# A change to a kernel

A Trainium2 kernel in raw Bass. Each change is traced through the code before it is run; then its result is given, and at the end why.

## The inputs

From the reference program:

~~~python
kernel_name = 'mk_flamingo_gated_d1_seqx_r4_356c52'
~~~

The reference program's inputs, by name, type and shape:

~~~text
x: float32 [32, 128, 512]
ctx_2048: float32 [32, 128, 512]
g_xattn: float32 [1]
g_ffn: float32 [1]
L0_xattn_q_w: float32 [512, 512]
L0_xattn_q_b: float32 [512]
L0_xattn_k_w: float32 [512, 512]
L0_xattn_k_b: float32 [512]
L0_xattn_v_w: float32 [512, 512]
L0_xattn_v_b: float32 [512]
L0_xattn_k_img_w: float32 [512, 512]
L0_xattn_k_img_b: float32 [512]
L0_xattn_v_img_w: float32 [512, 512]
L0_xattn_v_img_b: float32 [512]
L0_xattn_o_w: float32 [512, 512]
L0_xattn_o_b: float32 [512]
L0_xattn_norm_q_w: float32 [512]
L0_xattn_norm_k_w: float32 [512]
L0_xattn_norm_k_img_w: float32 [512]
L0_ffn_W_fc: float32 [2048, 512]
L0_ffn_W_proj: float32 [512, 2048]
~~~

## The kernel

This version passes the check below. Parts that the changes do not touch are left out, as marked.

~~~python
from contextlib import ExitStack
import concourse.bass as bass
from concourse import mybir
F32 = mybir.dt.float32
F16 = mybir.dt.float16
BF16 = mybir.dt.bfloat16
ALU = mybir.AluOpType
ACT = mybir.ActivationFunctionType
AX = mybir.AxisListType
P = 128
LN_EPS = 1e-5
QK_EPS = 1e-6
# ... lines 13 to 24 left out
def gated_cross_attention_kernel(nc, x, ctx_t, gains, wq_t, wk_t, wv_t, wo_t, q_b, k_b, o_b, norm_q, norm_k, v_b,
                                 w_fc_t, w_proj_t, out):
    NT = x.shape[0]
    D = x.shape[2]
    C = D // P
    HID = w_fc_t.shape[2]
    M = HID // P
    HD = 32
    H = D // HD
    J = 4
    NG = NT // J
    R = 2 * P
    UP = 4
    LAG = 4
    NU = HID * D // (P * 512)
    HALVES = 11
    TD = 3
    TABS = 4
    TAHEAD = 3
    PR = 3
    assert C == 4 and M == 4 * UP and H == 16 and NT % J == 0
    stack = ExitStack()
    with stack:
        def sb(name, shape, dt=F32):
            return stack.enter_context(nc.sbuf_tensor(name, shape, dt))
        def sem(name):
            return stack.enter_context(nc.semaphore(name))
        def sems(name, n):
            return [sem(f"{name}{i}") for i in range(n)]
        score_pair = stack.enter_context(nc.psum_tensor("score_pair", [P, 1024], F32))
        score_ps = [score_pair[:, 0:512], score_pair[:, 512:1024]]
        score_ps += [stack.enter_context(nc.psum_tensor(f"score_ps{i}", [P, 512], F32)) for i in (2, 3)]
        k_ps, q_ps, v_ps = score_ps[0:3]
        up_pair = stack.enter_context(nc.psum_tensor("up_pair", [P, 1024], F32))
        up_ps, up_b = up_pair[:, 0:512], up_pair[:, 512:1024]
        mix_pair = stack.enter_context(nc.psum_tensor("mix_pair", [P, 1024], F32))
        mix_ps, tr_a = mix_pair[:, 0:512], mix_pair[:, 512:1024]
        o_ps = tr_a
        fc_ps = mix_ps[:, 512 - 8 * NU:512]
        pv_ps = [bank[:, 0:8 * (HD + 1)].rearrange("p (b u d) -> p b u d", b=2, d=HD + 1) for bank in (mix_ps, tr_a)]
# ... lines 65 to 76 left out
        w_hi = [sb(f"w{n}_hi", [P, C, D], F16) for n in "qkvo"]
        w_lo = [sb(f"w{n}_lo", [P, C, D], F16) for n in "qkvo"]
# ... lines 79 to 83 left out
        w2 = sb("w2", [P, M, D], BF16)
        qb_sb = sb("qb_sb", [P, D])
        kb_sb = sb("kb_sb", [P, D])
        qk_norm = sb("qk_norm", [P, D])
        o_const = sb("o_const", [P, D])
# ... lines 89 to 103 left out
        x_sb = [sb(f"x_sb{i}", [P, D]) for i in range(4)]
        ctx_sb = [sb(f"ctx_sb{i}", [P, D]) for i in range(2)]
# ... lines 106 to 109 left out
        xn = sb("xn", [P, D])
        x_rows = sb("x_rows", [P, 2, D], F16)
        xt = sb("xt", [P, 2, D], F16)
# ... lines 113 to 121 left out
        ct_hi = sb("ct_hi", [P, D], F16)
        ct_lo = sb("ct_lo", [P, D], F16)
        q_raw = sb("q_raw", [P, D])
        k_raw = sb("k_raw", [P, D])
        square_out = sb("square_out", [P, D], BF16)
# ... lines 127 to 132 left out
        k_weighted = sb("k_weighted", [P, D])
        q_rows = sb("q_rows", [P, 2, D], F16)
        k_rows = sb("k_rows", [P, 2, D], F16)
        qt = sb("qt", [P, 2, D], F16)
        kt = sb("kt", [P, 2, D], F16)
# ... lines 138 to 147 left out
        at_rows = sb("at_rows", [P, 2, D], F16)
        at = sb("at", [P, 2, D], F16)
        at_hi, at_lo = at[:, 0, :], at[:, 1, :]
        x1 = [sb(f"x1_{j}", [P, D]) for j in range(LAG)]
# ... lines 152 to 155 left out
        x1n = sb("x1n", [P, D])
        x1_rows = sb("x1_rows", [P, 2, D], F16)
# ... lines 158 to 163 left out
        h_gain = sb("h_gain", [P, 2])
        out_sb = [sb(f"out_sb{i}", [P, D]) for i in range(2)]
        big = sb("big", [P, 4 * C * 512])
        stage = [big[:, s * 2048:(s + 1) * 2048] for s in range(4)]
        ht_hi, ht_lo = ([big[:, o + 4096 * i:o + 4096 * i + 2048].bitcast(F16) for i in range(2)] for o in (0, 2048))
        abs_w = [sb(f"abs_w{i}", [P, 1024], BF16) for i in range(TABS)]
        t_scale = [out_sb[0][:, :].bitcast(BF16), sb("t_scale1", [P, 1024], BF16), out_sb[1][:, :].bitcast(BF16)]
        pv_lo = t_scale[1][:, :].bitcast(F32).rearrange("p (i b u d) -> p i b u d", i=2, b=2, u=4)
        hh_parts = abs_w[0][:, 0:3 * R].rearrange("p (n r) -> p n r", n=3)
        vb_wide = x1[0][:, :].rearrange("p (c k) -> p c k", c=C)
        ob_in = x1[1]
        nk_in = x1[2]
# ... lines 176 to 196 left out
        out_free = sems("out_free", 2)
# ... lines 198 to 225 left out
        up_done, relu_ready, hhi_ready, h_ready, hlo_ready, hh_ready, hsum_ready = (
            sem(n) for n in ("up_done", "relu_ready", "hhi_ready", "h_ready", "hlo_ready", "hh_ready", "hsum_ready"))
        hms_ready, hrms_ready, hgain_ready = (sem(n) for n in ("hms_ready", "hrms_ready", "hgain_ready"))
        hss_done = sem("hss_done")
        ones_b_ready, hpart_ready = sem("ones_b_ready"), sems("hpart_ready", 4)
        down_done, out_ready = (sem(n) for n in ("down_done", "out_ready"))
# ... lines 232 to 235 left out
        def piece(t, f):
            return UP * t - 2 * UP + f
# ... lines 238 to 241 left out
        def ternary_place(p):
            if p < NU // 2:
                return w1[:, p // 2, p % 2 * 1024:(p % 2 + 1) * 1024]
            return w2[:, 2 * p - NU:2 * p - NU + 2, :].rearrange("p m d -> p (m d)")
# ... lines 246 to 248 left out
        def _(sp):
            def load_x(t, b):
                need(sp, x1_ready, t - 3)
                sp.dma_start(x_sb[b][:, :], x[bass.ds(t, 1), :, :]).then_inc(x_in[b], 16)
            def load_context(t, par):
                if t == 2:
                    sp.wait_ge(ctx_part_ready, 1)
                    sp.wait_ge(k_done, 1)
                    sp.wait_ge(v_done, 1)
                need(sp, clo_ready, t - 2)
                sp.dma_start(ctx_sb[par][:, :], ctx_t[bass.ds(t, 1), :, :]).then_inc(ctx_in[par], 16)
            def load_weight(s, w):
                sp.dma_start(stage[s], w).then_inc(stage_in[s], 16)
            def load_small(dst, src, done):
                sp.dma_start(dst[:, :], src).then_inc(done, 16)
            def load_ternary(b):
                if b < 4:
                    sp.wait_ge(w_lo_ready[b], 1)
                    sp.wait_ge((q_done, k_done, v_done, wov_done)[b], 1)
                else:
                    sp.wait_ge(abs_ready, 2 * (b - 2) + 2)
                    sp.wait_ge(sign_ready, 2 * (b - 2) + 2)
                s = ternary_stage(b)[0]
                src = w_fc_t[:, b, :] if b < 4 else w_proj_t[:, (b - 4) * 4:(b - 3) * 4, :]
                sp.dma_start(stage[s], src).then_inc(stage_in[s], 16)
            def chunks(tile):
                return tile[:, :, :].rearrange("p s (c n) -> p (s c) n", c=C)
            def flat(rows):
                return rows[:, :, :].rearrange("p s d -> p (s d)")
            def transpose_x(t):
                sp.wait_ge(xlo_ready, t)
                sp.wait_ge(q_done, t)
                sp.dma_start_transpose(chunks(xt), flat(x_rows)).then_inc(xt_in, 16)
            def transpose_q(t):
                sp.wait_ge(qlo_ready, t + 1)
                need(sp, s_done, t)
                sp.dma_start_transpose(chunks(qt), flat(q_rows)).then_inc(qt_in, 16)
            def transpose_k(t):
                sp.wait_ge(klo_ready, t + 1)
                need(sp, s_done, t)
                sp.dma_start_transpose(chunks(kt), flat(k_rows)).then_inc(kt_in, 16)
            def transpose_x1(t):
                sp.wait_ge(flo_ready, t + 1)
                need(sp, up_done, 2 * UP * (t // 2 - 1))
                sp.dma_start_transpose(ft[t // 2 % 2][:, :, t % 2 * P:(t % 2 + 1) * P], flat(x1_rows)).then_inc(ft_in, 16)
            def transpose_p(t, b):
                n = 4 * t + b
                sp.wait_ge(plo_ready, n + 1)
                if b == 0:
                    need(sp, alo_ready, t)
                else:
                    need(sp, pv_done, n - 3)
                sp.dma_start_transpose(chunks(pt[b]), flat(p_rows[n % PR])).then_inc(pt_in[b], 16)
            def transpose_at(t):
                sp.wait_ge(alo_ready, t + 1)
                need(sp, o_done, t)
                sp.dma_start_transpose(chunks(at), flat(at_rows)).then_inc(at_in, 16)
# ... lines 306 to 311 stand in the diff
                    transpose_p(t, b)
                transpose_x1(t - 1)
                store(NT - LAG - 2, (NT - 2) % LAG)
                transpose_at(t)
                store(NT - LAG - 1, (NT - 1) % LAG)
                transpose_x1(t)
            def slot(t):
                s = t - 1
                if t < NT:
                    transpose_p(t, 0)
                    transpose_p(t, 1)
                    transpose_p(t, 2)
                if t + 3 < NT:
                    load_context(t + 3, (t + 3) % 2)
                if t < NT:
                    transpose_p(t, 3)
                if t + 1 < NT:
                    transpose_k(t + 1)
                    transpose_q(t + 1)
                if t < NT:
                    transpose_at(t)
                if t + 3 < NT:
                    load_x(t + 3, (t + 3) % 4)
                if t + 2 < NT:
                    transpose_x(t + 2)
                if s >= 0 and t >= 3:
                    transpose_x1(s)
                if s >= LAG:
                    store(s - LAG, s % LAG)
            load_x(0, 0)
            load_context(0, 0)
            load_weight(0, wq_t)
            load_x(1, 1)
# ... lines 345 to 401 left out
            load_x(6, 2)
            transpose_p(3, 2)
            transpose_p(3, 3)
            load_ternary(7)
            transpose_k(4)
            transpose_q(4)
            transpose_at(3)
            transpose_p(4, 0)
            transpose_x(5)
            transpose_x1(2)
            transpose_p(4, 1)
            load_context(7, 1)
            transpose_p(4, 2)
            transpose_p(4, 3)
            load_context(6, 0)
            transpose_q(5)
            transpose_at(4)
            transpose_k(5)
            load_x(7, 3)
            transpose_x1(3)
            transpose_x(6)
            transpose_p(5, 0)
            transpose_p(5, 1)
            transpose_p(5, 2)
            transpose_p(5, 3)
            transpose_k(6)
            transpose_q(6)
            transpose_at(5)
            load_x(8, 0)
            transpose_x1(4)
            store(0, 0)
            load_context(8, 0)
            transpose_x(7)
# ... lines 435 to 444 stand in the diff
                pe.wait_ge(consts_ready, 5)
                pe.wait_ge(xn_ready, 1)
                for c in range(C):
                    last = nc.tensor.transpose(tr_a[:, c * P:(c + 1) * P], xn[:, c * P:(c + 1) * P], ident[:, :])
                last.then_inc(xt_done, 1)
            def project(dst, hi, lo, w, done):
                for c in range(C):
                    col = slice(c * P, (c + 1) * P)
                    nc.tensor.matmul(dst[:, :], hi[:, col], w_hi[w][:, c, :], start=(c == 0), stop=False)
                    nc.tensor.matmul(dst[:, :], hi[:, col], w_lo[w][:, c, :], start=False, stop=False)
                    last = nc.tensor.matmul(dst[:, :], lo[:, col], w_hi[w][:, c, :], start=False, stop=(c == C - 1))
                last.then_inc(done, 1)
            def project_first(dst, rows, w, done):
                pe.wait_ge(stage_in[w], 16)
                for c in range(C):
                    last = nc.tensor.matmul(dst[:, :], rows[:, c * P:(c + 1) * P], stage[w][:, c * D:(c + 1) * D],
                                            start=(c == 0), stop=(c == C - 1))
                last.then_inc(done, 1)
            def first_query():
                pe.wait_ge(xt_first_ready, 1)
                project_first(q_ps, xt_first, 0, q_done)
            def first_key():
                pe.wait_ge(ctx_in[0], 16)
                project_first(k_ps, ctx_sb[0], 1, k_done)
            def first_value():
                pe.wait_ge(ctx_in[0], 16)
                project_first(v_ps, ctx_sb[0], 2, v_done)
            def spread(dst, column, done, eye=ident):
                nc.tensor.matmul(dst[:, 0:P], column.to_broadcast([P, P]), eye[:, :], start=True, stop=True).then_inc(done, 1)
            def ffn_up(g, j, f, dst, banks=2):
                t, i, n = J * g + j, (j // 2 + 1) % 2, UP * (j % 2) + f
                if n == 0:
                    pe.wait_ge(ft_in, 16 * t)
                need(pe, relu_ready, piece(t, f) - banks + 1)
                if piece(t, f) == 0:
                    pe.wait_ge(tern_ready, NU // 2)
                    pe.wait_ge(raw_ready, HALVES)
                if t == J and f == 0:
                    pe.wait_ge(tscale_ready, 2 * NU)
                if f == 1 and j % 2 == 0 and g < NG:
                    need(pe, hms_ready, pairs_before(g, j))
                for u in range(2):
                    m = 2 * n + u
                    half = slice(u * R, (u + 1) * R)
                    for c in range(C):
                        w = w1[:, c, m * P:(m + 1) * P]
# ... lines 491 to 497 stand in the diff
                for m in blocks:
                    if t % 2 == 0 and m % 2 == 0:
                        pe.wait_ge(hlo_ready, UP * (t - t % 2) + m // 2 + 1)
# ... lines 501 to 508 stand in the diff
                pe.wait_ge(hsum_ready, 2 * UP * (t // 2 + 1))
                pe.wait_ge(relu_ready, UP * (t + 2))
                for i in range(2):
                    nc.tensor.matmul(up_ps[:, i:i + 1], hh_sum[:, i * P:(i + 1) * P], ones_col[:, :], start=True,
                                     stop=True).then_inc(hss_done, 1)
            def square_sums_split(t):
                if t == 2:
                    pe.wait_ge(ones_b_ready, 1)
                pe.wait_ge(hpart_ready[3], t // 2)
                pe.wait_ge(relu_ready, UP * (t + 2))
                for i in range(2):
                    for n in range(3):
                        last = nc.tensor.matmul(up_ps[:, i:i + 1], hh_parts[:, n, i * P:(i + 1) * P], ones_b[:, 0:1],
                                                start=(n == 0), stop=(n == 2))
                    last.then_inc(hss_done, 1)
            def group_sum(n, dst):
                nc.tensor.matmul(dst, group_mean[:, :], abs_w[n // 2 % TABS][:, n % 2 * 512:(n % 2 + 1) * 512], start=True,
                                 stop=True).then_inc(gsum_done, 1)
            def ternary_pair(p, t=0):
                if p == 0:
                    pe.wait_ge(ctx_top_ready, 2)
                pe.wait_ge(abs_ready, p + 1)
                need(pe, raw_ready, p)
                group_sum(2 * p, up_ps)
                group_sum(2 * p + 1, up_b)
                if p < NU // 2:
                    need(pe, attn_ready, 2 * t - 1)
                    for k in range(8):
                        last = nc.tensor.matmul(fc_ps[:, 16 * p + 2 * k:16 * p + 2 * k + 2], abs_w[p % TABS][:, k * P:(k + 1) * P],
                                                group_mean[:, 0:P:GROUP], start=True, stop=True)
                    last.then_inc(fc_cols, 1)
            def ternary_half(n):
# ... lines 541 to 543 left out
            def scores(t):
# ... lines 545 to 551 left out
                for u in range(4):
                    col = slice(u * P, (u + 1) * P)
                    for n, (q, k) in enumerate(((qt_hi, kt_hi), (qt_hi, kt_lo), (qt_lo, kt_hi))):
                        for b in range(4):
                            row = slice(b * HD, (b + 1) * HD)
                            last = nc.tensor.matmul(score_ps[b][:, col], q[row, col], k[row, col], start=(n == 0),
                                                    stop=(n == 2))
                last.then_inc(s_done, 1)
            def values(t):
                need(pe, x1_ready, t)
                need(pe, out_ready, t - LAG)
                if t == 0:
                    pe.wait_ge(attn_set, 2)
                    pe.wait_ge(setup_dve, 1)
                if t == 2:
                    pe.wait_ge(fc_top_ready, 1)
                for b in range(4):
                    pe.wait_ge(pt_in[b], 16 * t + 16)
                    for u in range(4):
                        h = 4 * u + b
                        q = slice(u * P, (u + 1) * P)
                        dst = pv_ps[b // 2][:, b % 2, u, :]
                        nc.tensor.matmul(dst, pt[b][:, 0, q], v_hi[:, h, :], start=True, stop=False)
                        nc.tensor.matmul(dst, pt[b][:, 0, q], v_lo[:, h, :], start=False, stop=False)
                        last = nc.tensor.matmul(dst, pt[b][:, 1, q], v_hi[:, h, :], start=False, stop=True)
                    last.then_inc(pv_done, 1)
            def wide_values(t):
                need(pe, x1_ready, t)
                need(pe, out_ready, t - LAG)
                for b in range(4):
# ... lines 582 to 586 left out
                    for u in range(4):
                        h = 4 * u + b
                        q = slice(u * P, (u + 1) * P)
                        dst = wide_ps[b // 2][:, b % 2, u, :]
                        nc.tensor.matmul(dst, pt[b][:, 0, q], v_both[:, h, :], start=True, stop=False)
                        last = nc.tensor.matmul(dst[:, 0:HD + 1], pt[b][:, 1, q], v_hi[:, h, :], start=False, stop=True)
                    last.then_inc(pv_done, 1)
            def project_out(t):
                if t == 0:
                    pe.wait_ge(w_lo_ready[3], 1)
                pe.wait_ge(ctx_top_ready, min(NT, t + 3))
                pe.wait_ge(at_in, 16 * t + 16)
                project(o_ps, at_hi, at_lo, 3, o_done)
            def spread_context(t, dst):
# ... lines 601 to 605 left out
                spread(dst, ctx_part[:, :], ctx_spread, ident_b)
            def spread_fc_top():
                pe.wait_ge(fc_top_part, 1)
                spread(mix_ps, fc_top[:, :], fc_top_spread)
            def spread_weight(s, dst):
# ... lines 611 to 615 left out
                spread(dst, w_top[:, s:s + 1], w_top_spread)
            def constant_row():
# ... lines 618 to 620 left out
                for c in range(C):
                    last = nc.tensor.matmul(tr_a[:, :], vb_wide[:, c, :], stage[3][:, c * D:(c + 1) * D], start=(c == 0),
                                            stop=(c == C - 1))
                last.then_inc(wov_done, 1)
            def next_keys(t):
# ... lines 626 to 629 left out
                project(k_ps, ct_hi, ct_lo, 1, k_done)
# ... lines 631 to 641 left out
            def next_context(t):
                pe.wait_ge(attn_ready, 2 * t + 2)
                pe.wait_ge(ctx_part_ready, t + 3)
                spread(tr_a, ctx_part[:, :], ctx_spread, ident_b)
            def warm(n, t=0):
                pe.wait_ge(w_hi_ready, 1)
                need(pe, attn_ready, 2 * t - 1)
                for _ in range(n):
                    nc.tensor.matmul(mix_ps[:, 0:384], group_mean[:, :], warm_rows, start=True, stop=True)
            def slot(t):
                s = t - 1
                g, j = s // J, s % J
                more = not last_slot(t)
                scores(t)
                ffn_down(s - LAG, range(4, 12), mix_ps)
                project_out(s)
                ffn_up(g, j, 0, up_b)
                ffn_down(s - LAG, range(12, 15), mix_ps)
                if more:
                    next_keys(t)
                ffn_down(s - LAG, range(15, 16), mix_ps)
                if s % 2 == 0:
                    square_sums_split(s - LAG)
                if more:
                    next_queries(t)
                    ffn_up(g, j, 1, up_ps)
                    next_values(t)
                wide_values(t)
                ffn_up(g, j, 2, up_b)
                if more:
                    ffn_up(g, j, 3, up_ps)
                if t + 2 < NT:
                    next_context(t)
                ffn_down(s + 1 - LAG, range(0, 4 if more else 16), mix_ps)
            def closing_slot():
                t, s, g = NT - 1, NT - 2, NG - 1
                scores(t)
                ffn_down(s - LAG, range(4, 12), mix_ps)
                project_out(s)
                ffn_down(s - LAG, range(12, 15), mix_ps)
                ffn_up(g, 2, 0, up_b)
                square_sums(s - LAG)
                ffn_down(s - LAG, range(15, 16), mix_ps)
# ... lines 685 to 702 stand in the diff
            first_rows()
            spread_weight(0, up_b)
            spread_weight(1, up_b)
            first_query()
            first_key()
            spread_weight(2, up_b)
            spread_weight(3, up_ps)
            spread_context(1, up_ps[:, P:2 * P])
            first_value()
            scores(0)
            constant_row()
            ternary_pair(0)
            next_keys(0)
            next_queries(0)
            next_values(0)
            values(0)
            warm(5, 1)
            next_context(0)
            ternary_pair(1, 1)
            ternary_pair(2, 1)
            warm(5, 1)
            ternary_pair(3, 1)
            warm(4, 1)
            scores(1)
            ternary_pair(4, 1)
            project_out(0)
            next_keys(1)
            next_queries(1)
            values(1)
            ternary_pair(5, 2)
            next_context(1)
            next_values(1)
            ternary_pair(6, 2)
            ternary_pair(7, 2)
            scores(2)
            project_out(1)
# ... lines 739 to 743 left out
            values(2)
# ... lines 745 to 751 left out
            project_out(2)
# ... lines 753 to 761 left out
            values(3)
# ... lines 763 to 772 left out
            project_out(3)
            ternary_half(27)
            next_keys(4)
            ternary_half(28)
            ffn_up(0, 3, 1, up_ps, 1)
            next_queries(4)
            next_values(4)
            values(4)
            ternary_half(29)
            ffn_up(0, 3, 2, up_ps, 1)
            ffn_down(0, range(0, 4), mix_ps)
            next_context(4)
            ternary_half(30)
            ffn_up(0, 3, 3, up_ps, 1)
            ternary_half(31)
            ffn_down(0, range(4, 12), mix_ps)
            scores(5)
            project_out(4)
            ffn_up(1, 0, 0, up_b)
            square_sums(0)
            ffn_up(1, 0, 1, up_ps)
            next_keys(5)
            next_queries(5)
            ffn_down(0, range(12, 15), mix_ps)
            ffn_down(0, range(15, 16), mix_ps)
            ffn_up(1, 0, 2, up_b)
            next_values(5)
            values(5)
            ffn_up(1, 0, 3, up_ps)
            next_context(5)
            ffn_down(1, range(0, 4), mix_ps)
            for t in range(6, NT - 1):
                slot(t)
            closing_slot()
            last_piece(0)
            ffn_down(NT - LAG, range(8, 12), k_ps)
# ... lines 809 to 825 stand in the diff
                nc.scalar.activation(dst, src, ACT.Copy, scale=scale).then_inc(done, 1)
            def x_first():
                act.wait_ge(xt_done, 1)
                copy_hi(xt_first, tr_a[:, :], xt_first_ready)
            def x_hi(t):
                act.wait_ge(xn_ready, t + 1)
                need(act, xt_in, 16 * (t - 1))
                copy_hi(x_rows[:, 0, :], xn[:, :], xhi_ready)
            def q_hi(t):
                act.wait_ge(qrms_ready, t + 1)
                need(act, qt_in, 16 * t)
                nc.scalar.activation(q_rows[:, 0, :], q_raw[:, :], ACT.Identity, scale=q_rms[:, :]).then_inc(qhi_ready, 1)
            def k_hi(t):
                act.wait_ge(kw_ready, t + 1)
                act.wait_ge(krms_ready, t + 1)
                need(act, kt_in, 16 * t)
                nc.scalar.activation(k_rows[:, 0, :], k_weighted[:, :], ACT.Identity,
                                     scale=k_rms[:, :]).then_inc(khi_ready, 1)
            def context_hi(t, par):
                act.wait_ge(ctx_scale_ready, t + 1)
                need(act, v_done, t)
                nc.scalar.activation(ct_hi[:, :], ctx_sb[par][:, :], ACT.Identity,
                                     scale=ctx_scale[:, :]).then_inc(chi_ready, 1)
            def square_sum(t, raw, raw_ready, total, done, other, others):
                act.wait_ge(raw_ready, t + 1)
                need(act, done, t)
                need(act, other, others)
                nc.scalar.activation(square_out[:, :], raw[:, :], ACT.Square,
                                     accum_out=total[:, :]).then_inc(done, 1)
            def v_hi_of(t):
                act.wait_ge(v_done, t + 1)
                need(act, pv_done, 4 * t)
# ... lines 858 to 863 left out
            def relu(g, j, f, src):
# ... lines 865 to 870 left out
                nc.scalar.activation(h_sb[k % 3][:, :], src[:, :], ACT.Relu, scale=relu_scale[:, :]).then_inc(relu_ready, 1)
            def halves(g, j, f):
                k, n = piece(J * g + j, f), UP * (j % 2) + f
                act.wait_ge(relu_ready, k + 1)
                nc.scalar.activation(ht_hi[(j // 2 + 1) % 2][:, n * 512:(n + 1) * 512], h_sb[k % 3][:, :],
# ... lines 876 to 881 left out
            def squares(g, j, f):
                k, n = piece(J * g + j, f), UP * (j % 2) + f
                act.wait_ge(h_ready, k + 1)
                if n == 0:
                    need(act, hss_done, 2 * pairs_before(g, j))
                    dst = hh_sum
                else:
                    need(act, hsum_ready, 2 * UP * pairs_before(g, j) + max(0, n - 2))
                    dst = hh_sb[f % 2]
                nc.scalar.activation(dst[:, :], h_sb[k % 3][:, :], ACT.Square).then_inc(hh_ready, 1)
# ... lines 892 to 915 left out
            def exps(t, b):
# ... lines 917 to 919 left out
                for u in range(4):
                    rows = score_ps[b][:, u * P:(u + 1) * P]
                    last = nc.scalar.activation(rows, rows, ACT.Exp, scale=exp_scale[:, :],
                                                bias=exp_bias[:, 4 * b + u:4 * b + u + 1])
                last.then_inc(exp_ready, 1)
            def probs_hi(t, b):
# ... lines 926 to 929 left out
                copy_hi(p_rows[n % PR][:, 0, :], score_ps[b][:, :], phi_ready)
# ... lines 931 to 999 left out
            def closing_slot():
                t, s, g = NT - 1, NT - 2, NG - 1
# ... lines 1002 to 1234 left out
            for j in range(2):
                for f in range(UP):
                    relu(NG, j, f, score_ps[1 + (UP * j + f) % 3])
                    halves(NG, j, f)
                    squares(NG, j, f)
        @block.vector
        def _(dve):
            def sub_lo(dst, src, hi, hi_ready, n, done):
                dve.wait_ge(hi_ready, n)
                nc.vector.tensor_tensor(dst, src, hi, ALU.subtract).then_inc(done, 1)
            def row_stats(src, raw, mv, pair, done, n):
# ... lines 1246 to 1252 left out
                nc.vector.tensor_scalar(pair[:, 1:2], mv[:, 1:2], LN_EPS, X_SCALE ** -2, ALU.add,
# ... lines 1254 to 1263 left out
            def context_top(t, spread=tr_a):
# ... lines 1265 to 1301 left out
            def context_lo(t, par):
                dve.wait_ge(chi_ready, t)
                dve.wait_ge(ctx_scale_ready, t + 1)
                need(dve, v_done, t)
                nc.vector.scalar_tensor_tensor(out=ct_lo[:, :], in0=ctx_sb[par][:, :], scalar=ctx_scale[:, :],
                                               in1=ct_hi[:, :], op0=ALU.mult, op1=ALU.subtract).then_inc(clo_ready, 1)
            def q_out(t):
                dve.wait_ge(q_done, t + 1)
                if t == 0:
                    dve.wait_ge(qb_in_ready, 16)
                need(dve, qlo_ready, t)
                nc.vector.scalar_tensor_tensor(out=q_raw[:, :], in0=q_ps[:, :],
                                               scalar=q_unscale[:, :] if t else 1.0 / X_SCALE, in1=qb_sb[:, :],
                                               op0=ALU.mult, op1=ALU.add).then_inc(qraw_ready, 1)
            def k_out(t):
                dve.wait_ge(k_done, t + 1)
                if t == 0:
                    dve.wait_ge(kb_in_ready, 16)
                need(dve, klo_ready, t)
                nc.vector.scalar_tensor_tensor(out=k_raw[:, :], in0=k_ps[:, :],
                                               scalar=k_unscale[:, :] if t else 1.0, in1=kb_sb[:, :],
                                               op0=ALU.mult, op1=ALU.add).then_inc(kraw_ready, 1)
            def v_lo_of(t):
                dve.wait_ge(vhi_ready, t + 1)
                if t == 0:
                    dve.wait_ge(v_scale_ready, 1)
                need(dve, pv_done, 4 * t)
                nc.vector.scalar_tensor_tensor(out=v_lo[:, :, 0:HD], in0=v_ps[:, :].rearrange("p (h d) -> p h d", d=HD),
                                               scalar=V_SCALE if t else v_scale_first[:, :], in1=v_hi[:, :, 0:HD], op0=ALU.mult,
                                               op1=ALU.subtract).then_inc(vlo_ready, 1)
            def ffn_out(g, j, src):
                dve.wait_ge(down_done, J * g + j - LAG + 1)
                dve.wait_ge(hgain_ready, pairs_before(g, j))
# ... lines 1335 to 1340 stand in the diff
                nc.vector.tensor_scalar(h_ms[:, :], up_ps[:, 0:2], ms_scale[:, :], FFN_EPS, ALU.mult,
                                        ALU.add).then_inc(hms_ready, 1)
            def hidden_split(t):
                if t == 2:
                    dve.wait_ge(tern_ready, NU)
                dve.wait_ge(hsum_ready, 2 * UP * (t // 2 + 1))
                need(dve, hss_done, t if t > 2 else 0)
                nc.vector.tensor_copy(hh_parts[:, 0, :], hh_sum[:, 0:R]).then_inc(hpart_ready[0], 1)
                dve.wait_ge(hpart_ready[0], t // 2)
                nc.vector.tensor_tensor(hh_sum[:, 0:R], hh_sum[:, 0:R], hh_parts[:, 0, :],
                                        ALU.subtract).then_inc(hpart_ready[1], 1)
                dve.wait_ge(hpart_ready[1], t // 2)
                nc.vector.tensor_copy(hh_parts[:, 1, :], hh_sum[:, 0:R]).then_inc(hpart_ready[2], 1)
                dve.wait_ge(hpart_ready[2], t // 2)
                nc.vector.tensor_tensor(hh_parts[:, 2, :], hh_sum[:, 0:R], hh_parts[:, 1, :],
                                        ALU.subtract).then_inc(hpart_ready[3], 1)
            def ternary_mask(p):
                dve.wait_ge(tscale_ready, 2 * p + 2)
                if p < NU // 2:
                    dve.wait_ge(fc_cols, p + 1)
                nc.vector.tensor_tensor(abs_w[p % TABS][:, :], abs_w[p % TABS][:, :], t_scale[p % TD][:, :],
                                        ALU.is_gt).then_inc(tmask_ready, 1)
            def ternary_clip(p):
                dve.wait_ge(raw_ready, p + 1)
                nc.vector.tensor_scalar(t_scale[p % TD][:, :], t_scale[p % TD][:, :], TERNARY_CLIP, None,
                                        ALU.max).then_inc(tscale_ready, 2)
            def ternary_half(n):
                p = n // 2
                dve.wait_ge(gsum_done, n + 1)
                need(dve, tsigned_ready, p - TD + 1)
                need(dve, tmask_ready, p - TD + 1)
                nc.vector.tensor_scalar(t_scale[p % TD][:, n % 2 * 512:(n % 2 + 1) * 512], up_b, TERNARY_CLIP, None,
                                        ALU.max).then_inc(tscale_ready, 1)
# ... lines 1374 to 1384 left out
            def score_top(t, b):
                n, heads = 4 * t + b, slice(4 * b, 4 * b + 4)
# ... lines 1387 to 1390 left out
                nc.vector.tensor_reduce(m_top[:, heads], score_ps[b][:, :].rearrange("p (u k) -> p u k", k=P), AX.X,
# ... lines 1392 to 1394 left out
                nc.vector.tensor_scalar(exp_bias[:, heads], m_top[:, heads], minus_scale[:, :], LOG_P_SCALE, ALU.mult,
                                        ALU.add).then_inc(bias_ready, 1)
            def probs_lo(t, b):
# ... lines 1398 to 1401 left out
                sub_lo(rows[:, 1, :], score_ps[b][:, :], rows[:, 0, :], phi_ready, n + 1, plo_ready)
            def x1_out(t, j):
                dve.wait_ge(o_done, t + 1)
                dve.wait_ge(xb_ready, t + 1)
                need(dve, out_ready, t - LAG + 1)
                nc.vector.scalar_tensor_tensor(out=x1[j][:, :], in0=o_ps[:, :], scalar=o_unscale[t % 3][:, :], in1=x_sb[j][:, :],
                                               op0=ALU.mult, op1=ALU.add).then_inc(x1_ready, 1)
            def x1_stats(t, j):
                dve.wait_ge(x1_ready, t + 1)
                need(dve, x1n_ready, t)
                row_stats(x1[j][:, :], ln2_raw, ln2_mv, ln2_in, ln2_ready, t)
# ... lines 1413 to 1421 left out
            def wide_attention(t, i):
# ... lines 1423 to 1427 left out
                nc.vector.tensor_tensor(rows, wide_ps[i][:, :, :, 0:HD],
                                        pv_lo[:, i],
                                        ALU.add).then_inc(attn_sum, 1)
# ... lines 1431 to 1464 left out
            def constant_row():
# ... lines 1466 to 1468 left out
                chain(nc.vector.tensor_tensor(o_const[:, :], tr_a[:, :], ob_in[:, :], ALU.add))
# ... lines 1470 to 1475 left out
            def ffn_scales():
                dve.wait_ge(fc_top_spread, 1)
                nc.vector.tensor_reduce(fc_top_all[:, :], mix_ps[:, 0:P], AX.X, ALU.max).then_inc(fc_top_ready, 1)
                dve.wait_ge(fc_top_ready, 1)
                chain(nc.vector.tensor_scalar(tmp_c[:, 1:2], fc_top_all[:, :], TERNARY_CLIP, D * X_SCALE / R_MAX, ALU.max, ALU.mult))
                chain(nc.vector.reciprocal(relu_scale[:, :], tmp_c[:, 1:2]))
                chain(nc.vector.tensor_scalar(tmp_c[:, 1:2], fc_top_all[:, :], TERNARY_CLIP, D / R_MAX, ALU.max, ALU.mult))
# ... lines 1483 to 1495 left out
            def slot(t):
# ... lines 1497 to 1506 left out
                if s % 2 == 0:
                    hidden_split(s - LAG)
# ... lines 1509 to 1518 left out
                ffn_out(g, j, mix_ps)
# ... lines 1520 to 1535 left out
            def closing_slot():
                t, s, g = NT - 1, NT - 2, NG - 1
# ... lines 1538 to 1542 left out
                ffn_out(g, 2, mix_ps)
# ... lines 1544 to 1550 left out
                ffn_out(g, 3, k_ps)
# ... lines 1552 to 1587 left out
            def constants():
# ... lines 1589 to 1593 left out
                nc.vector.memset(tmp_c[:, 0:1], 0.0).then_inc(out_free[0], 16)
                nc.vector.memset(tmp_c[:, 1:2], 0.0).then_inc(out_free[1], 16)
# ... lines 1596 to 1799 left out
            context_lo(6, 0)
            ternary_half(31)
            score_tops(5)
            hidden_mean_square(1, 0)
            probs_lo(5, 0)
            ternary_signed(14)
            ternary_signed(15)
            probs_lo(5, 1)
            next_context(7)
            next_rows(7)
            ternary_mask(14)
            ternary_mask(15)
            ternary_final(14)
            ternary_final(15)
            k_out(6)
            probs_lo(5, 2)
            probs_lo(5, 3)
            q_out(6)
            ffn_out(1, 0, mix_ps)
            x1_out(4, 0)
            k_lo(6)
            x1_stats(4, 0)
            q_lo(6)
            attention(5, 0)
            attention(5, 1)
            v_lo_of(6)
            normed_lo(4)
            attention_lo(5)
            context_top(7)
            context_scale(7, 1)
            x_lo(7)
            for t in range(6, NT - 1):
                slot(t)
# ... lines 1833 to 1842 stand in the diff
                count = t + 1
                if t == 0:
                    pool.wait_ge(consts_ready, 5)
                pool.wait_ge(pair_ready, 4 * t + 4)
                need(pool, done, t)
                nc.gpsimd.tensor_tensor(rstd[:, :], pair[:, 1:2], minus_half[:, 0:1], ALU.pow).then_inc(rstd_ready, 1)
                pool.wait_ge(consts_ready, 5)
                pool.wait_ge(rstd_ready, count)
                nc.gpsimd.tensor_scalar(dst, src, pair[:, 0:1], rstd[:, :], ALU.add, ALU.mult).then_inc(done, 1)
            def rms(t, ss, ss_ready, ms, ms_ready, scale, out_rms, done, used):
                count, before = t + 1, t
                pool.wait_ge(consts_ready, 5)
                pool.wait_ge(ss_ready, count)
                need(pool, used, before)
                nc.gpsimd.tensor_scalar(ms[:, :], ss[:, :], scale ** -2 / D, QK_EPS * scale ** -2, ALU.mult,
                                        ALU.add).then_inc(ms_ready, 1)
                pool.wait_ge(ms_ready, count)
                nc.gpsimd.tensor_tensor(out_rms[:, :], ms[:, :], minus_half[:, 0:1], ALU.pow).then_inc(done, 1)
            def x_norm(t, b):
                if t == 1:
                    pool.wait_ge(xt_done, 1)
                elif t > 1:
                    pool.wait_ge(xlo_ready, t - 1)
                norm_rows(t, x_sb[b][:, :], ln1_in, ln1_ready, ln1_rstd, ln1_rstd_ready, xn[:, :], xn_ready)
            def q_norm(t):
                rms(t, q_ss, qss_ready, q_ms, qms_ready, QK_SCALE, q_rms, qrms_ready, qlo_ready)
            def k_weight(t):
                if t == 0:
                    pool.wait_ge(qkn_ready, 1)
                pool.wait_ge(kraw_ready, t + 1)
                need(pool, klo_ready, t)
                nc.gpsimd.tensor_tensor(k_weighted[:, :], k_raw[:, :], qk_norm[:, :], ALU.mult).then_inc(kw_ready, 1)
            def k_rms_of(t):
                rms(t, k_ss, kss_ready, k_ms, kms_ready, 1.0, k_rms, krms_ready, klo_ready)
            def hidden_lo(g, j, f):
                k = piece(J * g + j, f)
                n = UP * (j % 2) + f
                i = (j // 2 + 1) % 2
                rows = slice(n * 512, (n + 1) * 512)
# ... lines 1882 to 1884 left out
                nc.gpsimd.tensor_tensor(ht_lo[i][:, rows], h_sb[k % 3][:, :], ht_hi[i][:, rows],
                                        ALU.subtract).then_inc(hlo_ready, 1)
            def hidden_sum(g, j, f):
                n = UP * (j % 2) + f
# ... lines 1889 to 1891 left out
                need(pool, hsum_ready, 2 * UP * pairs_before(g, j) + n - 1)
                nc.gpsimd.tensor_tensor(hh_sum[:, :], hh_sum[:, :], hh_sb[f % 2][:, :], ALU.add).then_inc(hsum_ready, 1)
                if n == 2 * UP - 1:
                    pool.wait_ge(hsum_ready, 2 * UP * pairs_before(g, j) + n)
                    nc.gpsimd.tensor_tensor(hh_sum[:, 0:R], hh_sum[:, 0:R], hh_sum[:, R:2 * R], ALU.add).then_inc(hsum_ready, 1)
            def hidden_gain(g, j):
# ... lines 1898 to 1903 left out
                nc.gpsimd.tensor_scalar(h_gain[:, :], h_rms[:, :], out_gain[:, :], 1.0, ALU.mult,
                                        ALU.mult).then_inc(hgain_ready, 1)
            def x1_norm(t, j):
                need(pool, flo_ready, t)
                norm_rows(t, x1[j][:, :], ln2_in, ln2_ready, ln2_rstd, ln2_rstd_ready, x1n[:, :], x1n_ready)
            def rows_plus_constant(t, j):
                if t == 0:
                    pool.wait_ge(setup_dve, 1)
                nc.gpsimd.tensor_tensor(x_sb[j][:, :], x_sb[j][:, :], o_const[:, :], ALU.add).then_inc(xb_ready, 1)
            def closing_slot():
                t, s, g = NT - 1, NT - 2, NG - 1
# ... lines 1915 to 2044 left out
            hidden_gain(NG, 0)
            for j in range(2):
                for f in range(UP):
                    hidden_lo(NG, j, f)
                    hidden_sum(NG, j, f)
            hidden_gain(NG, 2)
# ... lines 2051 to 2082 left out
~~~

## The check

Each version is built for the chip and then run in the instruction-level simulator with its race detector on. The run must end, and the outputs must be finite and agree with the reference within bounds. A version can fail by a data race, a semaphore race, a deadlock, NaN or inf, wrong values, a read of memory that it has not written, or a refusal by the build. The simulator fills memory that was never written with NaN and refuses most reads of bytes that still belong to an earlier tile.

## Change 1, to the kernel above

~~~diff
--- before.py
+++ after.py
@@ -306,6 +306,10 @@
             def store(t, i):
                 sp.wait_ge(out_ready, t + 1)
                 sp.dma_start(out[bass.ds(t, 1), :, :], out_sb[i % 2][:, :]).then_inc(out_free[i % 2], 16)
+            def store_half(i):
+                cols = slice(i * (D // 2), (i + 1) * (D // 2))
+                sp.wait_ge(out_ready, NT + i)
+                sp.dma_start(out[NT - 1, :, cols], out_sb[1][:, cols]).then_inc(out_free[1], 16)
             def last_transposes():
                 t = NT - 1
                 for b in range(4):
@@ -435,10 +439,12 @@
             for t in range(6, NT - 1):
                 slot(t)
             last_transposes()
-            for i in range(LAG):
+            for i in range(LAG - 1):
                 store(NT - LAG + i, i)
             for i in range(2):
-                sp.wait_ge(out_free[i], 16 * (NT // 2 + 1))
+                store_half(i)
+            for i in range(2):
+                sp.wait_ge(out_free[i], 16 * (NT // 2 + 1 + i))
         @block.tensor
         def _(pe):
             def first_rows():
@@ -491,7 +497,7 @@
                         nc.tensor.matmul(dst[:, half], w, ft[i][:, c, :], start=(c == 0), stop=False)
                         last = nc.tensor.matmul(dst[:, half], w, ft[i][:, C + c, :], start=False, stop=(c == C - 1))
                 last.then_inc(up_done, 1)
-            def ffn_down(t, blocks, dst):
+            def ffn_down(t, blocks, dst, cols=slice(0, 512)):
                 i = t // 2 % 2
                 if 0 in blocks and dst is mix_ps:
                     pe.wait_ge(attn_ready, min(2 * NT, 2 * (t + LAG) + 2))
@@ -501,8 +507,8 @@
                     if t == 0:
                         pe.wait_ge(tern_ready, (NU + m) // 2 + 1)
                     row = slice(m * R + t % 2 * P, m * R + t % 2 * P + P)
-                    nc.tensor.matmul(dst[:, :], ht_hi[i][:, row], w2[:, m, :], start=(m == 0), stop=False)
-                    last = nc.tensor.matmul(dst[:, :], ht_lo[i][:, row], w2[:, m, :], start=False, stop=(m == M - 1))
+                    nc.tensor.matmul(dst[:, cols], ht_hi[i][:, row], w2[:, m, cols], start=(m == 0), stop=False)
+                    last = nc.tensor.matmul(dst[:, cols], ht_lo[i][:, row], w2[:, m, cols], start=False, stop=(m == M - 1))
                     if m == M - 1:
                         last.then_inc(down_done, 1)
             def square_sums(t):
@@ -685,18 +691,19 @@
                 pe.wait_ge(plo_ready, 4 * t + 1)
                 ffn_down(t - LAG, range(0, 12), k_ps)
                 ffn_up(g, 2, 1, up_ps)
+                values(t)
                 ffn_down(t - LAG, range(12, 16), k_ps)
                 ffn_up(g, 2, 2, up_b)
-                values(t)
                 ffn_up(g, 2, 3, up_ps)
                 ffn_up(g, 3, 0, up_b)
+                project_out(t)
                 ffn_up(g, 3, 1, up_ps)
-                project_out(t)
                 pe.wait_ge(out_ready, NT - LAG)
                 ffn_down(NT - LAG, range(0, 4), k_ps)
                 ffn_up(g, 3, 2, up_b)
                 ffn_down(NT - LAG, range(4, 8), k_ps)
                 ffn_up(g, 3, 3, up_ps)
+                ffn_down(NT - 3, range(0, 4), mix_ps)
             def last_piece(n):
                 ffn_up(NG, n // UP, n % UP, score_ps[1 + n % 3], 3)
             spread_context(0, up_b)
@@ -809,17 +816,19 @@
             last_piece(1)
             ffn_down(NT - LAG, range(12, 16), k_ps)
             square_sums(NT - LAG)
+            for n in range(2, 5):
+                last_piece(n)
+                ffn_down(NT - 3, range(4 * n - 4, 4 * n), mix_ps)
             pe.wait_ge(x1_ready, NT)
-            for n in range(2, 6):
+            for n in range(5, 8):
                 last_piece(n)
-                ffn_down(NT - 3, range(4 * n - 8, 4 * n - 4), tr_a)
-            last_piece(6)
-            last_piece(7)
-            pe.wait_ge(out_ready, NT - LAG)
-            ffn_down(NT - 2, range(0, 16), mix_ps)
+                ffn_down(NT - 2, range(4 * n - 20, 4 * n - 16), tr_a)
+            ffn_down(NT - 2, range(12, 16), tr_a)
             square_sums(NT - 2)
-            pe.wait_ge(out_ready, NT - 2)
-            ffn_down(NT - 1, range(0, 16), tr_a)
+            pe.wait_ge(out_ready, NT - LAG + 1)
+            ffn_down(NT - 1, range(0, 16), k_ps, slice(0, D // 2))
+            pe.wait_ge(relu_ready, UP * (NT - 2) + 4 * UP)
+            ffn_down(NT - 1, range(0, 16), score_ps[1], slice(D // 2, D))
         @block.scalar
         def _(act):
             def copy_hi(dst, src, done, scale=1.0):
@@ -1335,6 +1344,13 @@
                 dve.wait_ge(out_free[j % 2], 16 * (2 * g - 1 + j // 2))
                 nc.vector.scalar_tensor_tensor(out=out_sb[j % 2][:, :], in0=src[:, :], scalar=h_gain[:, j % 2:j % 2 + 1],
                                                in1=x1[j][:, :], op0=ALU.mult, op1=ALU.add).then_inc(out_ready, 1)
+            def last_out(i):
+                cols = slice(i * (D // 2), (i + 1) * (D // 2))
+                dve.wait_ge(down_done, NT + i)
+                dve.wait_ge(hgain_ready, NT // 2)
+                dve.wait_ge(out_free[1], 16 * (NT // 2))
+                nc.vector.scalar_tensor_tensor(out=out_sb[1][:, cols], in0=score_ps[i][:, cols], scalar=h_gain[:, 1:2],
+                                               in1=x1[3][:, cols], op0=ALU.mult, op1=ALU.add).then_inc(out_ready, 1)
             def hidden_mean_square(g, j):
                 n = pairs_before(g, j)
                 dve.wait_ge(hss_done, 2 * n)
@@ -1833,10 +1849,11 @@
             closing_slot()
             hidden_mean_square(NG, 0)
             ffn_out(NG, 0, k_ps)
-            ffn_out(NG, 1, tr_a)
+            ffn_out(NG, 1, mix_ps)
             hidden_mean_square(NG, 2)
-            ffn_out(NG, 2, mix_ps)
-            ffn_out(NG, 3, tr_a)
+            ffn_out(NG, 2, tr_a)
+            last_out(0)
+            last_out(1)
         @block.gpsimd
         def _(pool):
             def norm_rows(t, src, pair, pair_ready, rstd, rstd_ready, dst, done):
~~~

### Trace

1. The hunks, in order.
- SP: new `store_half(i)` sends half of `out_sb[1]` to `out[NT - 1]`, waits `out_ready` at NT + i and increments `out_free[1]`.
- SP tail: three whole stores, two half stores, final waits `16 * (NT // 2 + 1 + i)`.
- PE `ffn_down`: a `cols` argument on `dst` and `w2`.
- PE `closing_slot`: `values(t)` and `project_out(t)` move earlier; `ffn_down(NT - 3, range(0, 4), mix_ps)` is added.
- PE tail: NT-3 goes to `mix_ps`, NT-2 to `tr_a`, NT-1 half to `k_ps` and half to `score_ps[1]`, with changed waits on `out_ready`, `x1_ready` and `relu_ready`.
- DVE: new `last_out(i)`.
- DVE tail: sources `mix_ps`, then `tr_a`, then the two halves.

2. Do the store counts agree? `constants` gives each `out_free` 16. Even tokens make NT/2 stores, so `out_free[0]` ends at 16(NT/2 + 1), the waited value for i = 0. Odd tokens make NT/2 - 1 whole stores plus two halves: 16 + 16(NT/2 - 1) + 32 = 16(NT/2 + 2), the value for i = 1. The Trainium skill's DMA page warns about two DMAs in flight sharing a semaphore. Here the last wait asks for the full sum, so no partial total can meet it. That count closes.

3. Can `last_out` overwrite `out_sb[1]` too soon? It waits `out_free[1]` at 16·NT/2, which needs the store of NT-3. `last_out(1)` asks the same value after `last_out(0)` has already seen it. `store_half(0)` reads columns 0..255 while `last_out(1)` writes 256..511, so they are disjoint. `out_ready` reaches NT-1 after `ffn_out(NG, 2, ...)`, then NT and NT+1, matching `store_half`. One PSUM input and SBUF operands are legal on the Vector engine.

4. The column slices. The default slice is the whole row. For NT-1, m runs 0..15 in each half with start at m = 0 and stop at m = 15. Each half increments `down_done` once: NT tokens give NT after the first half and NT+1 after the second. `last_out(i)` waits NT + i. The two halves lie in separate banks, so the zero regions do not meet. Shapes are [P, 256] on both sides.

5. Does the earlier `values(t)` meet live data in its banks? With t = NT-1 it waits `x1_ready` at NT-1 (so `tr_a` was read by `x1_out(NT-2)`) and `out_ready` at NT-5 (token NT-6 read from `mix_ps`). Both banks are free. Whether ACT or DVE places `relu(g, 2, 2)` or `ffn_out(g, 3, k_ps)` ahead of the last `probs_hi` or `probs_lo` stands in lines left out, so a cycle there can neither be shown nor excluded. The same holds for `project_out(t)` before `ffn_up(g, 3, 1, up_ps)`.

6. Is `mix_ps` free for NT-3? Block 0 waits `attn_ready` at min(2NT, 2NT + 4) = 2NT, hence after the attention reads. Blocks 0..3 are in `closing_slot`; n = 2, 3, 4 give 4..7, 8..11, 12..15. For this odd token there is no `hlo_ready` wait, but NT-4 in the same `ht` pair has already run those blocks with theirs earlier on PE. `ffn_out(NG, 1, mix_ps)` waits `down_done` at NT-2, the count after NT-3 completes.

7. `tr_a` for NT-2. `x1_ready` at NT puts it after `x1_out(NT-1)` read `o_ps`. Trips n = 5, 6, 7 give blocks 0..3, 4..7, 8..11, then 12..15. The token is even, so `hlo_ready` waits reach UP(NT-2) + 8 = 4NT, the total of eight pieces for each of NT/2 pairs. `ffn_out(NG, 2, tr_a)` waits NT-1. This closes.

8. `k_ps` for the first half of NT-1: its earlier content is NT-4. `out_ready` at NT-3 means token NT-4 was read out. This is enough.

9. `score_ps[1]` for the second half: it last held pieces n = 0, 3, 6, read by `relu`. The guard is `pe.wait_ge(relu_ready, UP * (NT - 2) + 4 * UP)`. With UP = 4 that is 4NT - 8 + 16 = 4NT + 8. What total does `relu_ready` reach? `piece(t, f)` is `UP * t - 2 * UP + f`, and `halves` waits for k + 1 after the relu of piece k. The last relu is `relu(NG, 1, 3, ...)`, t = NT + 1, so k = 4NT + 4 - 8 + 3 = 4NT - 1 and the count is 4NT.

10. Check that total independently. PE pieces: g = 0 has j = 2, 3, eight pieces; g = 1..NG-1 have sixteen each; `last_piece` has eight. The sum is 16·NG = 4NT. `square_sums(NT - 2)` waits `UP * (t + 2)` = 4NT, also the full total. For NT = 16: total 64, new wait 72. The final ACT loop ends at j = 1, f = 3, and the printed counts of `halves` and `ffn_up` leave no room for eight surplus increments. The wait is two tokens' worth of pieces beyond the end.

11. Consequence. PE stops at that wait with `relu_ready` at 4NT. The second half's matmuls never issue, `down_done` stays at NT, `last_out(1)` never runs, `out_ready` stays at NT, `store_half(1)` never issues, and SP never sees 16(NT/2 + 2). No later instruction on any engine can supply the missing eight.

12. Was an order lost by the removed waits? `square_sums(NT - 2)` overwrites `up_ps[:, 0:2]`, read by `hidden_mean_square(NG, 0)`. It waits for the final `hsum_ready`, and Pool issues `hidden_gain(NG, 0)` before those sums. That function's own wait is left out; no new fault is shown by this.

13. Weighing. The buffer, bank and store counts hold in the printed lines. The hidden order of step 5 could only stop the run earlier in the same way. The unreachable `relu_ready` value is certain on every schedule, so the forecast is a hang near the end of the kernel.

Verdict before the run: it deadlocks (chance of passing: 3 in 100).

### Result

The version deadlocked.

~~~text
DeadlockException: Deadlock detected!
simulate(): machine quiescent with 40 timeline(s) still parked — deadlock:
  core 0 I-1126: parked on SemWait { wait: SyncWait { sync_type: semaphore, id: 237, ant_name: Some("out_ready"), wait_mode: sem_ge_imm, wait_value: Some(33), wait_reg: None }, receive_overhead_ns: 0 }
  core 0 I-17773: parked on SemWait { wait: SyncWait { sync_type: semaphore, id: 236, ant_name: Some("down_done"), wait_mode: sem_ge_imm, wait_value: Some(33), wait_reg: None }, receive_overhead_ns: 11 }
  core 0 I-19709: parked on SemWait { wait: SyncWait { sync_type: semaphore, id: 97, ant_name: Some("barrier_Pool_Activation_PE_DVE_SP_release"), wait_mode: sem_ge_imm, wait_value: Some(1), wait_reg: None }, receive_overhead_ns: 4 }
  core 0 I-19717: parked on SemWait { wait: SyncWait { sync_type: semaphore, id: 96, ant_name: Some("barrier_Pool_Activation_PE_DVE_SP_gather"), wait_mode: sem_ge_imm, wait_value: Some(4), wait_reg: None }, receive_overhead_ns: 8 }
  core 0 I-9866: parked on SemWait { wait: SyncWait { sync_type: semaphore, id: 221, ant_name: Some("relu_ready"), wait_mode: sem_ge_imm, wait_value: Some(136), wait_reg: None }, receive_overhead_ns: 29 }
[cut]
~~~

## Trying a fix

Step 9 found this fault. The uncut part of the message shows relu_ready parked at wait_value 136, which is 4NT + 8 with NT = 32, against a total of 128. The out_ready and down_done waits at 33 are NT + 1, the followers of step 11.

~~~diff
--- before.py
+++ after.py
@@ -828,5 +828,5 @@
             pe.wait_ge(out_ready, NT - LAG + 1)
             ffn_down(NT - 1, range(0, 16), k_ps, slice(0, D // 2))
-            pe.wait_ge(relu_ready, UP * (NT - 2) + 4 * UP)
+            pe.wait_ge(relu_ready, UP * (NT - 2) + 2 * UP)
             ffn_down(NT - 1, range(0, 16), score_ps[1], slice(D // 2, D))
         @block.scalar
~~~

The wait becomes 4NT = 128, the final total, and covers the relu of piece n = 6, the last reader of score_ps[1], at count 127. square_sums(NT - 2) already waits for 128, so no new blocking arises. PE reached the parked wait, so the earlier moves of values and project_out did not stall. The remaining risk is the untested tail: two half stores on out_free[1], whose counts close, and the value check of both halves. Chance of passing: 92 in 100.

The patched version passed the check.

The pass confirms that 4NT is reachable and that the two half stores and the values hold; the patched version was not run on a chip. The patch cures the fault. It asks one increment more than `score_ps[1]` needs, but adds no order, since `square_sums(NT - 2)` earlier on PE waits for the same count. It gives up no part of the change, and the printed lines show no other place to mend.

## Why change 1 failed

A wait must not ask for more than its semaphore can reach by increments that do not themselves depend on that wait; here even all increments of the run fall short by eight. Before the change no guard was needed here: NT-1 went whole into `tr_a`, and `score_ps[1]` took no further writes after the last pieces. A chip would hang too (not run): the Trainium skill's page on debugging hangs lists unsatisfiable semaphore waits as a cause.

The trace in hindsight. The forecast was right, by the right cause. Steps 9 and 10 decided it, reaching the total by two counts; step 11 gave the chain to `down_done` and `out_ready` that the message shows. Step 10's NT = 16 was only an example; the message fits NT = 32. Step 5 left open whether the moved `values(t)` and `project_out(t)` close a cycle, resting on left-out ACT and DVE lines. PE reached the late wait, so they did not block this run, and the patched version keeps both moves and passes. Step 12 also left one wait in unseen lines, and the pass showed no fault there.

To carry over. When a change adds a wait or alters its threshold, count the increments of that semaphore that can arrive without the wait having passed, and compare that count with the threshold. Then check which increment the guarded data really needs.
